# A change to a kernel

A Trainium2 kernel in raw Bass. Each change is traced through the code before it is run; then its result is given, and at the end why.

## The inputs

The reference program's inputs, by name, type and shape:

~~~text
x: float32 [12500, 32]
src: int32 [400000]
dst: int32 [400000]
edge_attr_4: float32 [400000, 4]
edge_attr_8: float32 [400000, 8]
L0_gnn_W1: float32 [8, 64]
L0_gnn_b1: float32 [64]
L0_gnn_W2: float32 [64, 64]
L0_gnn_b2: float32 [64]
L0_gnn_W3: float32 [64, 256]
L0_gnn_b3: float32 [256]
L0_gnn_Ws: float32 [8, 8]
L0_gnn_Wv: float32 [8, 8]
L1_gnn_attn_w: float32 [64]
~~~

## The kernel

This version passes the check below. Parts that the changes do not touch are left out, as marked.

~~~python
from contextlib import ExitStack
import concourse.bass as bass
from concourse import mybir
ALU = mybir.AluOpType
ACT = mybir.ActivationFunctionType
AX = mybir.AxisListType.X
F32 = mybir.dt.float32
I32 = mybir.dt.int32
P = 128
N, D = 12500, 32
E = 400000
# ... lines 12 to 32 stand in the diff
BLOCKS = T // BT
PAIRS = BLOCKS // 2
assert BLOCKS == 2 * PAIRS + 1
NBATCH = 4
# ... lines 37 to 49 stand in the diff
    scan1 = nc.dram_tensor("scan1", (E, SW), F32, kind="Internal").ap()
    table = nc.dram_tensor("table", (N, TW), F32, kind="Internal").ap()
    starts = nc.dram_tensor("starts", (E, 1), F32, kind="Internal").ap()
    scan0_v = scan0.rearrange("(p t) d -> p t d", p=P)
# ... lines 54 to 57 left out
    with ExitStack() as ctx:
        def sb(name, shape, dt=F32):
            return ctx.enter_context(nc.sbuf_tensor(name, shape, dt))
        def pb(name, shape):
            return ctx.enter_context(nc.psum_tensor(name, shape, F32))
        def sem(name):
            return ctx.enter_context(nc.semaphore(name))
        w1s = sb("w1s", [2 * NB, P])
        b1s = sb("b1s", [P, 1])
        w2s = sb("w2s", [P, P])
        b2s = sb("b2s", [P, 1])
# ... lines 69 to 75 stand in the diff
        xts = big[0:D, 0:N].rearrange("d (j p) -> d j p", j=NJ)
        pen = big[:, 0:T]
        fill = big[:, T:2 * T]
        filled = big[:, 2 * T:3 * T]
        spare = big[:, 3 * T:4 * T]
        dstf = sb("dstf", [P, T])
        keep = sb("keep", [P, T])
# ... lines 83 to 98 stand in the diff
        def msgs(m, tiles):
            return msgs_f[:, m * CT * D:m * CT * D + tiles * D].rearrange("p (d t) -> p d t", t=tiles)
        sums = [sums_f[:, i * CT * D:(i + 1) * CT * D].rearrange("p (t d) -> p t d", d=D) for i in range(2)]
        state = sb("state", [P, D])
# ... lines 103 to 117 stand in the diff
        start_i = sb("start_i", [P, NJ], I32)
        deg = sb("deg", [P, NJ])
        has = sb("has", [P, NJ])
# ... lines 121 to 136 left out
        agg1 = msgs_f[:, 0:NJ * SW].rearrange("p (j w) -> p j w", j=NJ)
        h1 = sums_f[:, 0:NJ * TW].rearrange("p (j w) -> p j w", j=NJ)
        tval = sb("tval", [P, NJ])
# ... lines 140 to 146 stand in the diff
        acc_f = [msgs_f[:, i * TW * BT:(i + 1) * TW * BT] for i in range(2)]
        decay_f = msgs_f[:, 2 * TW * BT:3 * TW * BT]
# ... lines 149 to 151 left out
        hid = pb("hid", [P, 2, 512])
        tpw = [pb(f"tpw{i}", [P, 3 * 512]) for i in range(2)]
        def tpw_v(b):
            return tpw[b][:, 0:GT * NTP].rearrange("p (t c) -> p t c", t=GT)
# ... lines 156 to 177 stand in the diff
        edge_row_in, edge_row_out = sem("edge_row_in"), sem("edge_row_out")
        edge_new_ready = sem("edge_new_ready")
        batch_in = [[sem(f"batch{l}_in{i}") for i in range(NBATCH)] for l in range(2)]
        h1_ready, table_out, starts_out = sem("h1_ready"), sem("table_out"), sem("starts_out")
        fill_in, out_ready, out_stored = sem("fill_in"), sem("out_ready"), sem("out_stored")
        idx1_in = [sem(f"idx1_in{i}") for i in range(2)]
        ring_in = [sem(f"ring_in{i}") for i in range(2)]
        ring_used, block_step, exp_ready, row0_ready = sem("ring_used"), sem("block_step"), sem("exp_ready"), sem("row0_ready")
        run_ready, run_stored = sem("run_ready"), [sem(f"run_stored{i}") for i in range(2)]
        decay_ready = sem("decay_ready")
        added, scanned1 = sem("added"), sem("scanned1")
        block = ctx.enter_context(nc.Block())
        @block.sync
        def _(sp):
# ... lines 192 to 194 left out
            for k in range(2):
                sp.dma_start(idx1[:, k, :], src[:, k * BT:(k + 1) * BT]).then_inc(idx1_in[k], 16)
            sp.dma_start(rad[:, 0:HALF, :], radial_t[:, 0:HALF * HC]).then_inc(rad_in[0], 16)
            for half in range(2):
                units = slice(half * HR, (half + 1) * HR)
                sp.dma_start(b1s[units, :], b1).then_inc(weights_in, 16)
                sp.dma_start(b2s[units, :], b2).then_inc(weights_in, 16)
            sp.wait_ge(blocks_cleared, 2)
            for half in range(2):
                units = slice(half * HR, (half + 1) * HR)
# ... lines 205 to 210 stand in the diff
            sp.dma_start(w3s[HR:HR + 1, :], b3).then_inc(w3_in, 16)
            sp.wait_ge(cleared, 3)
            sp.dma_start(big[:, 0:4 * T], sh).then_inc(edges_in, 16)
            sp.dma_start(sums_f[:, 0:T].bitcast(I32), dst_v).then_inc(edges_in, 16)
            sp.dma_start(rad[:, HALF:SLOTS, :], radial_t[:, HALF * HC:SLOTS * HC]).then_inc(rad_in[1], 16)
            sp.dma_start(starts_v, msgs_f[:, 0:T]).then_inc(starts_zeroed, 16)
            sp.dma_start(firsts_r[:, :], dst_edges[0:1, :].to_broadcast([TW, P])).then_inc(edges_in, 16)
            sp.dma_start(lasts_r[:, :], dst_edges[1:2, :].to_broadcast([TW, P])).then_inc(edges_in, 16)
            sp.dma_start(wselfs[:, :], w_self).then_inc(x_in, 16)
            sp.dma_start(attns[:, :], attn.to_broadcast([P, 2 * D])).then_inc(x_in, 16)
            sp.dma_start(xs[0:NP_, :, :], x.rearrange("(p j) d -> p j d", p=NP_)).then_inc(x_in, 16)
            def refill(it):
# ... lines 223 to 233 stand in the diff
                sp.wait_ge(sums_ready, it + 1)
                sp.dma_start(scan0_v[:, bass.ds(it * CT, CT), :], sums[m]).then_inc(sums_stored[m], 16)
            refill(0)
            with sp.Fori(0, ITERS // 2 - 1) as pair:
                for m in range(2):
                    refill(pair * 2 + m + 1)
                    store_sums(pair * 2 + m, m)
# ... lines 241 to 252 stand in the diff
                             h1[0:NP_, b * BJ:(b + 1) * BJ, :]).then_inc(table_out, 16)
            sp.wait_ge(starts_out, 16 * NJ)
            sp.wait_ge(self_ready, -(-NJ // SJ))
            sp.dma_start(fill, starts_v).then_inc(fill_in, 16)
            def next_block(b, pair, k):
                sp.wait_ge(ring_in[k], pair * (16 * BT) + 16 * BT)
                sp.dma_start(idx1[:, k, :], src[:, bass.ds(b * BT + 2 * BT, BT)]).then_inc(idx1_in[k], 16)
# ... lines 260 to 273 left out
            sp.wait_ge(idx_in[1], 16 * (ITERS + 1))
            sp.wait_ge(rad_in[1], 16 * (ITERS + 1))
            sp.wait_ge(idx1_in[1], 16 * (PAIRS + 1))
        @block.gpsimd
        def _(pool):
            def gather(dest, source, index):
                return pool.indirect_dma_start(out=dest, out_offset=None, in_=source,
                                               in_offset=bass.IndirectOffsetOnAxis(ap=index, axis=0))
            def scatter(dest, source, index):
# ... lines 283 to 295 stand in the diff
                pool.nop(nofuse=True)
                for t in range(BT):
                    gather(ring[:, k, t, :], table[:, :], idx1[:, k, t:t + 1]).then_inc(ring_in[k], 16)
            def patch(scan, width, layer):
                gather(edge_row[:, 0:width], scan[:, :], first_i[:, :]).then_inc(edge_row_in, 16)
                pool.wait_ge(edge_new_ready, layer + 1)
                scatter(scan[:, :], edge_new[:, 0:width], first_i[:, :]).then_inc(edge_row_out, 16)
                pool.wait_ge(edge_row_out, 16 * (layer + 1))
            def gather_nodes(agg, scan, layer):
# ... lines 305 to 320 stand in the diff
                               base=0, pattern=[[-1, P]], channel_multiplier=1).then_inc(ident_ready, 1)
            pool.wait_ge(masks_ready, 1)
            pool.wait_ge(sums_stored[0], 16 * (ITERS // 2 + 2))
            pool.wait_ge(sums_stored[1], 16 * (ITERS // 2 + 1))
# ... lines 325 to 338 left out
            pool.wait_ge(run_stored[1], 16 * (PAIRS + 1))
            patch(scan1, SW, 1)
# ... lines 341 to 378 stand in the diff
                pe.wait_ge(to_pe, turns[0])
                pe.transpose(out_ap, in_ap, ident[0:size, 0:size]).then_inc(from_pe, 1)
# ... lines 381 to 385 left out
            pe.wait_ge(tpw_used, LAST + 3)
            for j in range(NJ):
                bank, at = j // SJ, j % SJ
                bank_ap = hid[:, 0, :] if bank == 6 else tpw[bank // 3][:, (bank % 3) * 512:(bank % 3 + 1) * 512]
                mm = pe.matmul(bank_ap[0:NP_, at * D:(at + 1) * D], xts[:, j, :], wselfs[:, :],
                               start=True, stop=True)
                if at == SJ - 1 or j == NJ - 1:
                    mm.then_inc(self_ready, 1)
# ... lines 394 to 396 left out
            turn(hid[0:TW, 1, P:2 * P], ends[:, 1, :], P)
            turn(hid[:, 1, 0:TW], cr[5][:, :], TW)
# ... lines 399 to 464 stand in the diff
                               ACT.Copy).then_inc(keep8_ready, 1)
            def collect(it, m, before, tiles):
                act.wait_ge(scanned, it + 2)
# ... lines 468 to 497 stand in the diff
                act.wait_ge(to_act, turns[0])
                act.activation(out_ap, in_ap, function).then_inc(from_act, 1)
# ... lines 500 to 523 left out
        def _(dve):
            done = [0]
            def link(ins):
                done[0] += 1
                ins.then_inc(vec_step, 1)
                dve.wait_ge(vec_step, done[0])
# ... lines 530 to 536 left out
            dve.memset(w1s[:, :], 0.0).then_inc(blocks_cleared, 1)
            dve.memset(w2s[:, :], 0.0).then_inc(blocks_cleared, 1)
            dve.memset(w3s[:, :], 0.0).then_inc(cleared, 1)
# ... lines 540 to 560 stand in the diff
            dve.memset(keep[:, 0:1], 0.0)
            link(dve.tensor_tensor(keep[:, 1:T], dstf[:, 1:T], dstf[:, 0:T - 1], ALU.is_equal))
            link(dve.tensor_copy(enter[:, :], keep[:, 0:T:CT]))
# ... lines 564 to 623 stand in the diff
                                         op0=ALU.mult, op1=ALU.add).then_inc(entered, 1)
            def scan(it, m, part, tiles):
                piece = msgs_f[:, m * CT * D + part * PIECE * tiles:m * CT * D + (part + 1) * PIECE * tiles]
                if part == 0:
                    dve.wait_ge(entered, it + 1)
                    dve.wait_ge(keep8_ready, it + 1)
# ... lines 630 to 671 stand in the diff
            link(dve.tensor_tensor(cont_r[:, 1:P], firsts_r[:, 1:P], lasts_r[:, 0:P - 1], ALU.is_equal))
            link(dve.tensor_tensor(chain_r[:, :], firsts_r[:, :], lasts_r[:, :], ALU.is_equal))
# ... lines 674 to 676 left out
            link(dve.tensor_scalar(msgs_f[:, 0:T], dstf[:, :], dstf[:, 0:1], 0.0, ALU.is_equal, ALU.add,
                                   accum_out=fcount[:, :]))
            dve.scalar_tensor_tensor(out=first_i[:, :], in0=fcount[:, :], scalar=-1.0, in1=bases[:, 0:1],
                                     op0=ALU.add, op1=ALU.add).then_inc(masks_ready, 1)
            def carry_sums(width):
# ... lines 682 to 688 left out
                dve.sem_inc(to_pe, 1)
                turned()
            carry_sums(D)
# ... lines 692 to 700 stand in the diff
            link(dve.tensor_tensor(deg[:, :], upto[1][:, 1:], upto[1][:, 0:NJ], ALU.subtract))
# ... lines 702 to 707 left out
            for bank in range(-(-NJ // SJ)):
# ... lines 709 to 711 left out
                part = xs[0:NP_, bank * SJ:bank * SJ + cols, :].rearrange("p j d -> p (j d)")
# ... lines 713 to 754 left out
            def softmax_block(b, pair, k):
# ... lines 756 to 785 left out
                first = acc[k][:, :, 0]
# ... lines 787 to 833 left out
            for b in range(NBATCH):
# ... lines 835 to 840 left out
                layernorm(xs[0:NP_, js, :]).then_inc(out_ready, 1)
                dve.wait_ge(out_ready, b + 1)
def kernel(**inputs):
# ... lines 844 to 846 left out
    get = {k: np.asarray(a) for k, a in inputs.items()}
# ... lines 848 to 881 stand in the diff
            for k, a in arrays.items()]
    args.append(nc.dram_tensor("out_nodes", (N, D), F32, kind="ExternalOutput").ap())
    build(nc, *args)
    r = run_bass_kernel_spmd(nc, [arrays], core_ids=[0])
    nodes = r.results[0]["out_nodes"]
    return np.concatenate([nodes[:, 0:MUL], nodes[:, MUL:].reshape(N, 3, MUL).transpose(0, 2, 1).reshape(N, 3 * MUL)],
                          axis=1)
~~~

## The check

Each version is built for the chip and then run in the instruction-level simulator with its race detector on. The run must end, and the outputs must be finite and agree with the reference within bounds. A version can fail by a data race, a semaphore race, a deadlock, NaN or inf, wrong values, a read of memory that it has not written, or a refusal by the build. The simulator fills memory that was never written with NaN and refuses most reads of bytes that still belong to an earlier tile.

## Change 1, to the kernel above

~~~diff
--- before.py
+++ after.py
@@ -12,21 +12,25 @@
 T = E // P
 MUL, NB, HR = 8, 8, 64
 NTP = 4 * MUL * MUL
-GT = 5
+GT = 6
 GC = GT * P
 HC = GC // 2
-SLOTS = 6
+SLOTS = 4
 HALF = SLOTS // 2
 ITERS = T // (GT * SLOTS)
 CT = SLOTS * GT
 PIECE = 8
 LAST = ITERS * SLOTS
-LAST_T = ITERS * SLOTS * GT
-assert LAST_T + GT == T and ITERS % 2 == 0 and SLOTS % 2 == 0 and D // PIECE < SLOTS
+LAST_T = ITERS * CT
+REST = T - LAST_T
+XW = 3 * MUL + 3 * MUL
+NC = 6
+assert 0 < REST <= GT and ITERS % 2 == 0 and SLOTS % 2 == 0 and D // PIECE == SLOTS
 NP_, NJ = 125, 100
 FIRSTS = 800
 ROW = E // FIRSTS
-assert NP_ * NJ == N and ITERS >= NJ + 1
+SEARCHES = 103
+assert NP_ * NJ == N and NJ + 2 <= SEARCHES < ITERS and SEARCHES % 2 == 1
 TW = D + 1
 SW = D + 2
 BT = 25
@@ -37,13 +41,13 @@
 BJ = NJ // NBATCH
 SJ = 512 // D
 TPAD = (ITERS + 1) * SLOTS * GT
-assert (BLOCKS + 1) * BT <= TPAD
+SPAD = max(TPAD, (BLOCKS + 1) * BT)
 ABSENT = 1 << 20
 BLOCK_STEPS = 6
 BIG = 1.0e30
 EPS = 1e-5
-def build(nc, x, x_t, src, dst, dst_firsts, dst_edges, sh, radial_t, w1, b1, w2, b2, w3, b3, w_self,
-          attn, base, out):
+def build(nc, x, x_wide, x_t, src, dst, dst_firsts, dst_edges, sh, radial_t, w1, b1, w2, b2, w3, b3, w_self,
+          attn, base, nodes, out):
     dst_v = dst.rearrange("(p t) -> p t", p=P)
     dst_rows = dst.rearrange("(r c) -> r c", c=ROW)
     scan0 = nc.dram_tensor("scan0", (E, D), F32, kind="Internal").ap()
@@ -69,7 +73,7 @@
         w3s = sb("w3s", [P, NTP])
         wselfs = sb("wselfs", [D, D])
         attns = sb("attns", [P, 2 * D])
-        bases = sb("bases", [P, 2])
+        bases = sb("bases", [P, 1])
         ident = sb("ident", [P, P])
         big = sb("big", [P, TPAD * 4])
         sh_v = big[:, :].rearrange("p (t k) -> p t k", k=4)
@@ -83,16 +87,14 @@
         xs = sb("xs", [P, NJ, D])
         idx = sb("idx", [P, SLOTS, GT], I32)
         rad = sb("rad", [2 * NB, SLOTS, HC])
-        sh0 = sb("sh0", [P, SLOTS * GT])
-        rows = sb("rows", [P, SLOTS, GT, D])
+        rows = sb("rows", [P, SLOTS, GT, XW])
         hid1 = sb("hid1", [P, HC])
         hid2 = sb("hid2", [P, 2, GC])
-        amps = sb("amps", [P, 2, 2, GT, 3 * MUL])
-        bprod = sb("bprod", [P, GT, 3, MUL])
-        PA = GT * MUL * 3 * MUL
-        prod = sb("prod", [P, 2 * PA])
-        red = sb("red", [P, 2, HALF * GT, 3 * MUL])
-        tmp = sb("tmp", [P, HALF * GT, D])
+        bprod = sb("bprod", [P, HALF * GT, 3, MUL])
+        prod_f = sb("prod", [P, 2 * GT * NC * MUL * MUL])
+        prod = prod_f[:, :].rearrange("p (b t j u w) -> p b t j u w", b=2, j=NC, u=MUL, w=MUL)
+        red = sb("red", [P, CT, NC, MUL])
+        tmp = sb("tmp", [P, CT, 3, MUL])
         msgs_f = sb("msgs", [P, 120 * D])
         sums_f = sb("sums", [P, 120 * D])
         keep8 = sb("keep8", [P, 2, PIECE * CT])
@@ -103,15 +105,14 @@
         enter = sb("enter", [P, ITERS + 1])
         firsts = sb("firsts", [P, FIRSTS], I32)
         junk = sb("junk", [P, FIRSTS])
-        node_a = sb("node_a", [P, 1])
-        node_b = sb("node_b", [P, 1])
-        acc_a = sb("acc_a", [P, 1])
-        acc_b = sb("acc_b", [P, 1])
-        acc_c = sb("acc_c", [P, 1])
+        nodes_s = sb("nodes_s", [P, SEARCHES + 1])
+        firsts_less = sb("firsts_less", [P, SEARCHES + 1])
+        junk_row = sb("junk_row", [P, ROW])
+        half_firsts = sb("half_firsts", [P, 1])
         row_i = sb("row_i", [P, 1], I32)
         dst_row = sb("dst_row", [P, ROW], I32)
-        rows_all = sb("rows_all", [P, ITERS])
-        cnt_all = sb("cnt_all", [P, ITERS])
+        rows_all = [sb(f"rows_all{i}", [P, NJ + 1]) for i in range(2)]
+        cnt_all = sb("cnt_all", [P, SEARCHES])
         upto = [sb(f"upto{i}", [P, NJ + 1]) for i in range(2)]
         end_f = sb("end_f", [P, NJ])
         end_i = sb("end_i", [P, NJ], I32)
@@ -140,7 +141,7 @@
         v = [sb(f"v{i}", [P, BJ, D]) for i in range(3)]
         q = [sb(f"q{i}", [P, BJ]) for i in range(6)]
         idx1 = sb("idx1", [P, 2, BT], I32)
-        ring = sb("ring", [P, 2, BT, TW])
+        ring = prod_f[:, 0:2 * BT * TW].rearrange("p (k t w) -> p k t w", k=2, w=TW)
         score = sb("score", [P, 2, BT])
         diff = sb("diff", [P, 2, BT])
         acc = [msgs_f[:, i * TW * BT:(i + 1) * TW * BT].rearrange("p (f t) -> p f t", t=BT) for i in range(2)]
@@ -156,22 +157,19 @@
         weights_in, w3_in, edges_in, x_in = sem("weights_in"), sem("w3_in"), sem("edges_in"), sem("x_in")
         cleared, w3_scaled, starts_zeroed = sem("cleared"), sem("w3_scaled"), sem("starts_zeroed")
         blocks_cleared = sem("blocks_cleared")
-        row_cleared = sem("row_cleared")
         ident_base, ident_ready = sem("ident_base"), sem("ident_ready")
         idx_in = [sem(f"idx_in{i}") for i in range(2)]
         rad_in = [sem(f"rad_in{i}") for i in range(2)]
-        rows_in = [sem(f"rows_in{i}") for i in range(SLOTS)]
-        hid1_psum, hid1_ready = sem("hid1_psum"), sem("hid1_ready")
-        hid2_psum, hid2_ready = sem("hid2_psum"), sem("hid2_ready")
+        rows_in = [sem(f"rows_in{i}") for i in range(2)]
+        layers_done, hid_ready = sem("layers_done"), sem("hid_ready")
         tpw_ready, tpw_used = sem("tpw_ready"), sem("tpw_used")
-        sh0_ready, amp_ready = sem("sh0_ready"), sem("amp_ready")
-        prod_a_ready, tmp0_ready = sem("prod_a_ready"), sem("tmp0_ready")
         bprod_ready, b_ready = sem("bprod_ready"), sem("b_ready")
-        red_ready, m0_ready, tmp_ready = sem("red_ready"), sem("m0_ready"), sem("tmp_ready")
-        m1_ready, sums_ready, sums_stored = sem("m1_ready"), sem("sums_ready"), [sem(f"sums_stored{i}") for i in range(2)]
+        red_ready, scaled, msgs_ready = sem("red_ready"), sem("scaled"), sem("msgs_ready")
+        sums_ready, sums_stored = sem("sums_ready"), [sem(f"sums_stored{i}") for i in range(2)]
         entered = sem("entered")
         keep_ready, keep8_ready, scanned = sem("keep_ready"), sem("keep8_ready"), sem("scanned")
-        search_step, row_ready, dst_row_in = sem("search_step"), sem("row_ready"), sem("dst_row_in")
+        firsts_counted, row_ready, dst_row_in = sem("firsts_counted"), sem("row_ready"), sem("dst_row_in")
+        row_counted = sem("row_counted")
         vec_step, masks_ready, nodes_ready = sem("vec_step"), sem("masks_ready"), sem("nodes_ready")
         to_pe, from_pe, to_act, from_act = sem("to_pe"), sem("from_pe"), sem("to_act"), sem("from_act")
         x_t_in, self_ready = sem("x_t_in"), sem("self_ready")
@@ -205,6 +203,7 @@
                 sp.dma_start(w1s[half * NB:(half + 1) * NB, units], w1).then_inc(weights_in, 16)
                 sp.dma_start(w2s[units, units], w2).then_inc(weights_in, 16)
             sp.dma_start(bases[:, :], base).then_inc(weights_in, 16)
+            sp.dma_start(nodes_s[:, :], nodes).then_inc(weights_in, 16)
             sp.dma_start(firsts[:, :], dst_firsts.to_broadcast([P, FIRSTS])).then_inc(weights_in, 16)
             sp.wait_ge(cleared, 1)
             sp.dma_start(w3s[0:HR, :], w3).then_inc(w3_in, 16)
@@ -223,11 +222,10 @@
                 for h in range(2):
                     nxt = it * (SLOTS * GT) + (SLOTS + h * HALF) * GT
                     at = it * (SLOTS * HC) + (SLOTS + h * HALF) * HC
-                    for k in range(h * HALF, (h + 1) * HALF):
-                        sp.wait_ge(rows_in[k], it * (16 * GT) + 16 * GT)
+                    sp.wait_ge(rows_in[h], it * (16 * GT * HALF) + 16 * GT * HALF)
                     sp.dma_start(idx[:, h * HALF:(h + 1) * HALF, :],
                                  src[:, bass.ds(nxt, HALF * GT)]).then_inc(idx_in[h], 16)
-                    sp.wait_ge(hid1_psum, it * SLOTS + (h + 1) * HALF)
+                    sp.wait_ge(layers_done, it * SLOTS + (h + 1) * HALF)
                     sp.dma_start(rad[:, h * HALF:(h + 1) * HALF, :],
                                  radial_t[:, bass.ds(at, HALF * HC)]).then_inc(rad_in[h], 16)
             def store_sums(it, m):
@@ -241,12 +239,10 @@
             refill(ITERS - 1)
             for m in range(2):
                 store_sums(ITERS - 2 + m, m)
-            sp.wait_ge(m1_ready, 2 * ITERS + 1)
-            sp.wait_ge(amp_ready, SLOTS + LAST + 1)
-            sp.wait_ge(bprod_ready, SLOTS + LAST + 1)
+            sp.wait_ge(msgs_ready, ITERS + 1)
             sp.dma_start(xts, x_t).then_inc(x_t_in, 16)
             sp.wait_ge(sums_ready, ITERS + 1)
-            sp.dma_start(scan0_v[:, LAST_T:T, :], sums[0][:, 0:GT, :]).then_inc(sums_stored[0], 16)
+            sp.dma_start(scan0_v[:, LAST_T:T, :], sums[0][:, 0:REST, :]).then_inc(sums_stored[0], 16)
             for b in range(NBATCH):
                 sp.wait_ge(h1_ready, b + 1)
                 sp.dma_start(table_v[:, b * BJ:(b + 1) * BJ, :],
@@ -283,13 +279,19 @@
                 return pool.indirect_dma_start(out=dest, in_=source, in_offset=None,
                                                out_offset=bass.IndirectOffsetOnAxis(ap=index, axis=0),
                                                bounds_check=E - 1, oob_is_err=False)
-            def gather_group(it, k):
-                pool.wait_ge(bprod_ready, it * SLOTS + k + 1)
-                pool.wait_ge(amp_ready, it * SLOTS + k + 1)
-                pool.wait_ge(idx_in[k // HALF], it * 16 + 16)
+            def gather_tiles(k):
+                for t in range(GT):
+                    gather(rows[:, k, t, :], x_wide[:, :], idx[:, k, t:t + 1]).then_inc(rows_in[k // HALF], 16)
+            def gather_again(it, k):
+                pool.wait_ge(tpw_used, it * SLOTS + k - 1)
+                if k % HALF == 0:
+                    pool.wait_ge(idx_in[k // HALF], it * 16 + 16)
                 pool.nop(nofuse=True)
-                for t in range(GT):
-                    gather(rows[:, k, t, :], x[:, :], idx[:, k, t:t + 1]).then_inc(rows_in[k], 16)
+                gather_tiles(k)
+            def gather_dst_row(it):
+                pool.wait_ge(row_ready, it + 1)
+                pool.nop(nofuse=True)
+                gather(dst_row[:, :], dst_rows[:, :], row_i[:, :]).then_inc(dst_row_in, 16)
             def gather_block(b, pair, k):
                 pool.wait_ge(ring_used, b + 1)
                 pool.wait_ge(idx1_in[k], pair * 16 + 16)
@@ -305,16 +307,21 @@
                 for j in range(NJ):
                     gather(agg[:, j, :], scan[:, :], end_i[:, j:j + 1])\
                         .then_inc(batch_in[layer][j // BJ], 16)
-            pool.memset(row_i[:, :], 0).then_inc(row_cleared, 1)
-            pool.wait_ge(row_cleared, 1)
-            with pool.Fori(0, ITERS) as it:
+            for k in range(SLOTS):
+                if k % HALF == 0:
+                    pool.wait_ge(idx_in[k // HALF], 16)
+                gather_tiles(k)
+                if k == 2:
+                    gather_dst_row(0)
+            with pool.Fori(1, SEARCHES) as it:
                 for k in range(SLOTS):
-                    gather_group(it, k)
-                    if k == HALF - 1:
-                        pool.wait_ge(row_ready, it + 1)
-                        pool.nop(nofuse=True)
-                        gather(dst_row[:, :], dst_rows[:, :], row_i[:, :]).then_inc(dst_row_in, 16)
-            gather_group(ITERS, 0)
+                    gather_again(it, k)
+                    if k == 2:
+                        gather_dst_row(it)
+            with pool.Fori(SEARCHES, ITERS) as it:
+                for k in range(SLOTS):
+                    gather_again(it, k)
+            gather_again(ITERS, 0)
             pool.memset(ident[:, :], 0.0).then_inc(ident_base, 1)
             pool.wait_ge(ident_base, 1)
             pool.affine_select(out=ident[:, :], in_=ident[:, :], compare_op=ALU.not_equal, fill=1.0,
@@ -341,38 +348,31 @@
             gather_nodes(agg1, scan1, 1)
         @block.tensor
         def _(pe):
-            def layer1(g, it, k):
-                pe.wait_ge(rad_in[k // HALF], it * 16 + 16)
-                pe.wait_ge(hid1_ready, g + 1)
-                pe.matmul(hid[:, 0, 0:HC], w1s[:, :], rad[:, k, :], start=True, stop=True).then_inc(hid1_psum, 1)
-            def layer2(g):
-                pe.wait_ge(hid1_ready, g + 2)
-                pe.wait_ge(hid2_ready, g + 1)
-                pe.nop(nofuse=True)
-                pe.matmul(hid[:, 1, 0:HC], w2s[:, :], hid1[:, :], start=True, stop=True).then_inc(hid2_psum, 1)
-            def layer3(g, b, tiles):
-                if tiles[0] == 0:
-                    pe.wait_ge(hid2_ready, g + 2)
-                    pe.wait_ge(tpw_used, g + 1)
-                for t in tiles:
-                    mm = pe.matmul(tpw_v(b)[:, t, :], hid2[:, b, t * P:(t + 1) * P], w3s[:, :],
-                                   start=True, stop=True)
-                if tiles[-1] == GT - 1:
-                    mm.then_inc(tpw_ready, 1)
-            pe.wait_ge(weights_in, 16 * 10)
+            def layer1(it, k):
+                if k % HALF == 0:
+                    pe.wait_ge(rad_in[k // HALF], it * 16 + 16)
+                pe.matmul(hid[:, 0, 0:HC], w1s[:, :], rad[:, k, :], start=True, stop=True).then_inc(layers_done, 1)
+            def layers(g, it, k):
+                pe.wait_ge(hid_ready, g + 1)
+                pe.matmul(hid[:, 1, 0:HC], w2s[:, :], hid1[:, :], start=True, stop=True)
+                layer1((it + 1) if k == SLOTS - 1 else it, (k + 1) % SLOTS)
+            def layer3(g, b):
+                pe.wait_ge(tpw_used, g + 1)
+                for t in range(GT):
+                    at = t % 2 * HC + t // 2 * P
+                    mm = pe.matmul(tpw_v(b)[:, t, :], hid2[:, b, at:at + P], w3s[:, :], start=True, stop=True)
+                mm.then_inc(tpw_ready, 1)
+            pe.wait_ge(weights_in, 16 * 11)
             pe.wait_ge(w3_scaled, 1)
-            layer1(0, 0, 0)
-            layer2(0)
+            layer1(0, 0)
+            layers(0, 0, 0)
+            layers(1, 0, 1)
             with pe.Fori(0, ITERS) as it:
                 for k in range(SLOTS):
                     g = it * SLOTS + k
-                    nxt = (it + 1) if k == SLOTS - 1 else it
-                    layer1(g + 1, nxt, (k + 1) % SLOTS)
-                    layer3(g, k % 2, range(0, 3))
-                    layer2(g + 1)
-                    layer3(g, k % 2, range(3, GT))
-            layer3(LAST, 0, range(0, 3))
-            layer3(LAST, 0, range(3, GT))
+                    layer3(g, k % 2)
+                    layers(g + 2, it + 1 if k + 2 >= SLOTS else it, (k + 2) % SLOTS)
+            layer3(LAST, 0)
             turns = [0]
             def turn(out_ap, in_ap, size):
                 turns[0] += 1
@@ -399,66 +399,37 @@
             turn(hid[:, 1, P:P + TW], cr[4][:, :], TW)
         @block.scalar
         def _(act):
-            steps = 6
             def silu1():
-                act.activation(hid1[:, :], hid[:, 0, 0:HC], ACT.Silu, bias=b1s[:, :]).then_inc(hid1_ready, 1)
-            def silu2(b, half):
-                units = slice(half * HR, (half + 1) * HR)
-                return act.activation(hid2[0:HR, b, half * HC:(half + 1) * HC], hid[units, 1, 0:HC], ACT.Silu,
-                                      bias=b2s[units, :])
-            def hidden(g, b, after=()):
-                act.wait_ge(hid1_psum, g + 1)
-                act.wait_ge(hid2_psum, g + 1)
-                silu1()
-                for part in after:
-                    part()
-                act.wait_ge(hid2_psum, g + 2)
-                silu2(b, 0)
-                silu2(b, 1).then_inc(hid2_ready, 1)
-            def spread_sh0(tile, h):
-                act.activation(sh0[:, h * HALF * GT:(h + 1) * HALF * GT],
-                               sh_v[:, bass.ds(tile, HALF * GT), 0], ACT.Copy).then_inc(sh0_ready, 1)
-            def amplitudes(g, it, k, b, spread):
-                act.wait_ge(rows_in[k], it * (16 * GT) + 16 * GT)
-                act.wait_ge(tpw_used, g + 1)
-                act.wait_ge(sh0_ready, spread)
-                for t in range(GT):
-                    act.activation(amps[:, b, 1, t, :], rows[:, k, t, MUL:], ACT.Copy,
-                                   scale=sh0[:, k * GT + t:k * GT + t + 1])
-                act.activation(amps[:, b, 0, :, MUL:].rearrange("p t (c u) -> p t c u", c=2),
-                               rows[:, k, :, 0:MUL].unsqueeze(2).to_broadcast([P, GT, 2, MUL]),
-                               ACT.Copy).then_inc(amp_ready, 1)
+                return act.activation(hid1[:, :], hid[:, 0, 0:HC], ACT.Silu, bias=b1s[:, :])
+            def hidden(g, b):
+                act.wait_ge(layers_done, g + 2)
+                for half in range(2):
+                    units = slice(half * HR, (half + 1) * HR)
+                    act.activation(hid2[0:HR, b, half * HC:(half + 1) * HC], hid[units, 1, 0:HC], ACT.Silu,
+                                   bias=b2s[units, :])
+                silu1().then_inc(hid_ready, 1)
+            def count_firsts(it):
+                act.activation(junk[:, :], firsts[:, :], ACT.Sign, bias=nodes_s[:, bass.ds(it + 1, 1)], scale=-1.0,
+                               accum_out=firsts_less[:, bass.ds(it + 1, 1)]).then_inc(firsts_counted, 1)
+            def choose_row(it):
+                act.wait_ge(firsts_counted, it + 1)
+                act.nop(nofuse=True)
+                act.activation(row_i[:, :], firsts_less[:, bass.ds(it, 1)], ACT.Relu, bias=half_firsts[:, :],
+                               scale=0.5).then_inc(row_ready, 1)
+            def count_row(it):
+                act.wait_ge(dst_row_in, it * 16 + 16)
+                act.nop(nofuse=True)
+                act.activation(junk_row[:, :], dst_row[:, :], ACT.Sign, bias=nodes_s[:, bass.ds(it, 1)], scale=-1.0,
+                               accum_out=cnt_all[:, bass.ds(it, 1)]).then_inc(row_counted, 1)
             def search(it, k):
-                n = it * steps
                 if k == 0:
-                    act.wait_ge(search_step, n + 2)
-                    act.activation(junk[:, :], firsts[:, :], ACT.Sign, bias=node_a[:, :], scale=-1.0,
-                                   accum_out=acc_a[:, :]).then_inc(search_step, 1)
-                if k == 1:
-                    act.wait_ge(search_step, n + 3)
-                    act.activation(acc_c[:, :], acc_a[:, :], ACT.Copy, scale=0.5, bias=FIRSTS / 2 - 1.0)\
-                       .then_inc(search_step, 1)
+                    choose_row(it)
                 if k == 2:
-                    act.wait_ge(dst_row_in, it * 16 + 16)
-                    act.activation(junk[:, 0:ROW], dst_row[:, :], ACT.Sign, bias=node_b[:, :], scale=-1.0,
-                                   accum_out=acc_b[:, :]).then_inc(search_step, 1)
+                    count_row(it)
                 if k == 3:
-                    act.wait_ge(search_step, n + 5)
-                    act.activation(cnt_all[:, bass.ds(it, 1)], acc_b[:, :], ACT.Copy).then_inc(search_step, 1)
-                    act.activation(rows_all[:, bass.ds(it, 1)], acc_c[:, :], ACT.Relu)
-                    act.activation(row_i[:, :], acc_c[:, :], ACT.Relu).then_inc(row_ready, 1)
-                if k == 4:
-                    act.activation(node_b[:, :], node_a[:, :], ACT.Copy).then_inc(search_step, 1)
-                if k == 5:
-                    act.wait_ge(search_step, n + 7)
-                    act.activation(node_a[:, :], node_a[:, :], ACT.Copy, bias=1.0).then_inc(search_step, 1)
-            act.wait_ge(weights_in, 16 * 10)
-            act.activation(node_a[:, :], bases[:, 1:2], ACT.Copy).then_inc(search_step, 1)
-            act.activation(node_b[:, :], bases[:, 1:2], ACT.Copy).then_inc(search_step, 1)
-            act.wait_ge(edges_in, 16 * 4)
-            spread_sh0(0, 0)
+                    count_firsts(it)
+            act.wait_ge(weights_in, 16 * 11)
             act.wait_ge(cleared, 4)
-            act.wait_ge(keep_ready, 1)
             def spread_keep(it, m, tiles):
                 act.activation(keep8[:, m, 0:PIECE * tiles].rearrange("p (f t) -> p f t", t=tiles),
                                keep[:, bass.ds(it * CT, tiles)].unsqueeze(1).to_broadcast([P, PIECE, tiles]),
@@ -468,30 +439,32 @@
                 act.wait_ge(sums_stored[m], before * 16 + 16)
                 act.activation(sums[m][:, 0:tiles, :], msgs(m, tiles).rearrange("p d t -> p t d"), ACT.Copy)\
                    .then_inc(sums_ready, 1)
-            def iteration(it, m, before):
+            def iteration(it, m, before, searching):
                 for k in range(SLOTS):
                     g = it * SLOTS + k
-                    nxt, kn = ((it + 1) if k == SLOTS - 1 else it), (k + 1) % SLOTS
-                    parts = [lambda: amplitudes(g + 1, nxt, kn, kn % 2, nxt * 2 + 1 + kn // HALF)]
+                    hidden(g + 2, k % 2)
                     if k == 1:
-                        parts.insert(0, lambda: spread_sh0(it * (SLOTS * GT) + HALF * GT, 1))
-                    if k == 2:
-                        parts.append(lambda: spread_keep(it, m, CT))
-                    if k == SLOTS - 2:
-                        parts.insert(0, lambda: spread_sh0(it * (SLOTS * GT) + SLOTS * GT, 0))
-                    parts.append(lambda: search(it, k))
+                        spread_keep(it, m, CT)
+                    if searching:
+                        search(it, k)
                     if k == SLOTS - 1 and before is not None:
-                        parts.append(lambda: collect(it - 1, 1 - m, before, CT))
-                    hidden(g + 1, kn % 2, parts)
-            hidden(0, 0, [lambda: amplitudes(0, 0, 0, 0, 1)])
-            iteration(0, 0, None)
-            with act.Fori(0, ITERS // 2 - 1) as pair:
-                iteration(pair * 2 + 1, 1, pair)
-                iteration(pair * 2 + 2, 0, pair)
-            iteration(ITERS - 1, 1, ITERS // 2 - 1)
+                        collect(it - 1, 1 - m, before, CT)
+            act.wait_ge(layers_done, 1)
+            silu1().then_inc(hid_ready, 1)
+            hidden(0, 0)
+            hidden(1, 1)
+            act.wait_ge(keep_ready, 1)
+            iteration(0, 0, None, True)
+            with act.Fori(0, SEARCHES // 2) as pair:
+                iteration(pair * 2 + 1, 1, pair, True)
+                iteration(pair * 2 + 2, 0, pair, True)
+            with act.Fori(SEARCHES // 2, ITERS // 2 - 1) as pair:
+                iteration(pair * 2 + 1, 1, pair, False)
+                iteration(pair * 2 + 2, 0, pair, False)
+            iteration(ITERS - 1, 1, ITERS // 2 - 1, False)
             collect(ITERS - 1, 1, ITERS // 2 - 1, CT)
-            spread_keep(ITERS, 0, GT)
-            collect(ITERS, 0, ITERS // 2, GT)
+            spread_keep(ITERS, 0, REST)
+            collect(ITERS, 0, ITERS // 2, REST)
             turns = [0]
             def apply(out_ap, in_ap, function):
                 turns[0] += 1
@@ -540,21 +513,18 @@
             dve.memset(msgs_f[:, :], 0.0).then_inc(cleared, 1)
             dve.memset(big[:, 4 * T:4 * TPAD], 0.0).then_inc(cleared, 1)
             link(dve.memset(hid2[:, :, :], 0.0))
-            dve.memset(hid2[HR:HR + 1, :, :], 1.0).then_inc(cleared, 1)
-            dve.sem_inc(bprod_ready, SLOTS)
-            dve.sem_inc(amp_ready, SLOTS)
+            dve.memset(hid2[HR:HR + 1, :, :], 1.0)
+            dve.memset(half_firsts[:, :], FIRSTS / 2.0 - 1.0)
+            dve.memset(firsts_less[:, 0:1], 0.0).then_inc(cleared, 1)
+            dve.sem_inc(firsts_counted, 1)
             dve.sem_inc(tpw_used, 2)
-            dve.sem_inc(row_ready, 1)
-            dve.sem_inc(hid1_ready, 1)
-            dve.sem_inc(hid2_ready, 1)
-            dve.sem_inc(hid2_psum, 1)
             for m in range(2):
                 dve.sem_inc(sums_stored[m], 16)
             dve.sem_inc(ring_used, 2)
             for k in range(2):
                 dve.sem_inc(run_stored[k], 16)
             dve.wait_ge(w3_in, 32)
-            w110 = w3s[:, 0:3 * MUL * MUL].rearrange("p (w u) -> p w u", w=MUL)[:, :, 0:MUL]
+            w110 = w3s[:, 0:MUL * MUL]
             dve.tensor_scalar(w110, w110, 1.0 / 3.0 ** 0.5, None, ALU.mult).then_inc(w3_scaled, 1)
             dve.wait_ge(edges_in, 16 * 4)
             link(dve.tensor_copy(dstf[:, :], sums_f[:, 0:T].bitcast(I32)))
@@ -564,60 +534,59 @@
             link(dve.memset(keep[:, 0:T:CT], 0.0))
             dve.sem_inc(keep_ready, 1)
             dve.wait_ge(starts_zeroed, 16)
-            def bsum(g, it, k, b):
-                dve.wait_ge(rows_in[k], it * (16 * GT) + 16 * GT)
+            def bsum(n, it, h, count=HALF):
+                slots, tiles = slice(h * HALF, h * HALF + count), count * GT
+                dve.wait_ge(rows_in[h], it * (16 * GT * HALF) + 16 * tiles)
                 dve.tensor_tensor(
-                    bprod[:, :, :, :], rows[:, k, :, MUL:].rearrange("p t (i u) -> p t i u", i=3),
-                    sh_v[:, bass.ds(g * GT, GT), 1:4].unsqueeze(3).to_broadcast([P, GT, 3, MUL]),
+                    bprod[:, 0:tiles, :, :],
+                    rows[:, slots, :, 3 * MUL:].rearrange("p k t (i u) -> p (k t) i u", i=3),
+                    sh_v[:, bass.ds(n * (HALF * GT), tiles), 1:4].unsqueeze(3).to_broadcast([P, tiles, 3, MUL]),
                     ALU.mult).then_inc(bprod_ready, 1)
-            def bsum_end(g, b):
-                dve.wait_ge(bprod_ready, g + SLOTS + 1)
-                dve.tensor_reduce(amps[:, b, 0, :, 0:MUL], bprod[:, :, :, :].rearrange("p t i u -> p t u i"),
-                                  AX, ALU.add).then_inc(b_ready, 1)
-            def products(g, b):
+            def bsum_end(n, h, count=HALF):
+                slots, tiles = slice(h * HALF, h * HALF + count), count * GT
+                dve.wait_ge(bprod_ready, n + 1)
+                dve.tensor_reduce(rows[:, slots, :, 0:MUL].rearrange("p k t u -> p (k t) u"),
+                                  bprod[:, 0:tiles, :, :].rearrange("p t i u -> p t u i"), AX, ALU.add)\
+                   .then_inc(b_ready, 1)
+            def products(g, k, b, n):
                 w = tpw_v(b)
+                if k % HALF == 0:
+                    dve.wait_ge(b_ready, n + 1)
                 dve.wait_ge(tpw_ready, g + 1)
-                dve.wait_ge(amp_ready, g + SLOTS + 1)
-                dve.wait_ge(b_ready, g + 1)
                 dve.tensor_tensor(
-                    prod[:, 0:PA].rearrange("p (t w u) -> p t w u", t=GT, w=MUL),
-                    w[:, :, 0:3 * MUL * MUL].rearrange("p t (w u) -> p t w u", w=MUL),
-                    amps[:, b, 0, :, :].unsqueeze(2).to_broadcast([P, GT, MUL, 3 * MUL]),
-                    ALU.mult).then_inc(prod_a_ready, 1)
+                    prod[:, b, :, 0:3, :, :],
+                    w[:, :, 0:3 * MUL * MUL].rearrange("p t (c u w) -> p t c u w", c=3, u=MUL),
+                    rows[:, k, :, 0:3 * MUL].rearrange("p t (c u) -> p t c u", c=3).unsqueeze(4)
+                    .to_broadcast([P, GT, 3, MUL, MUL]),
+                    ALU.mult)
                 dve.tensor_tensor(
-                    prod[:, PA:].rearrange("p (t i w u) -> p t i w u", t=GT, i=3, w=MUL),
-                    w[:, :, 3 * MUL * MUL:].rearrange("p t (w u) -> p t w u", w=MUL).unsqueeze(2)
+                    prod[:, b, :, 3:NC, :, :],
+                    w[:, :, 3 * MUL * MUL:].rearrange("p t (u w) -> p t u w", u=MUL).unsqueeze(2)
                     .to_broadcast([P, GT, 3, MUL, MUL]),
-                    amps[:, b, 1, :, :].rearrange("p t (i u) -> p t i u", i=3).unsqueeze(3)
+                    rows[:, k, :, 3 * MUL:].rearrange("p t (i u) -> p t i u", i=3).unsqueeze(4)
                     .to_broadcast([P, GT, 3, MUL, MUL]),
                     ALU.mult).then_inc(tpw_used, 1)
-            def reduce(g, at):
+            def reduce(g, k):
                 dve.wait_ge(tpw_used, g + 3)
-                dve.tensor_reduce(red[:, :, at:at + GT, :].rearrange("p h t c -> p h (t c)"),
-                                  prod[:, :].rearrange("p (h n u) -> p h n u", h=2, u=MUL),
-                                  AX, ALU.add).then_inc(red_ready, 1)
-            def messages(g, n, m, chunk, tile, sh_tile, tiles):
-                c = red[:, 0, 0:tiles, :].rearrange("p t (w c) -> p t w c", c=3)
-                dve.wait_ge(red_ready, g + 1)
-                dve.tensor_tensor(
-                    tmp[:, 0:tiles, MUL:].rearrange("p t (i w) -> p t i w", i=3),
-                    c[:, :, :, 1].unsqueeze(2).to_broadcast([P, tiles, 3, MUL]),
-                    sh_v[:, bass.ds(sh_tile, tiles), 1:4].unsqueeze(3).to_broadcast([P, tiles, 3, MUL]),
-                    ALU.mult).then_inc(tmp_ready, 1)
-                dve.tensor_tensor(
-                    tmp[:, 0:tiles, 0:MUL], c[:, :, :, 2],
-                    sh_v[:, bass.ds(sh_tile, tiles), 0:1].to_broadcast([P, tiles, MUL]),
-                    ALU.mult).then_inc(tmp0_ready, 1)
-                dve.wait_ge(tmp_ready, n + 1)
-                dve.tensor_tensor(msgs(m, chunk)[:, MUL:, tile:tile + tiles].rearrange("p d t -> p t d"), tmp[:, 0:tiles, MUL:],
-                                  red[:, 1, 0:tiles, :], ALU.add).then_inc(m1_ready, 1)
-                dve.wait_ge(tmp0_ready, n + 1)
-                dve.tensor_tensor(msgs(m, chunk)[:, 0:MUL, tile:tile + tiles].rearrange("p d t -> p t d"), tmp[:, 0:tiles, 0:MUL],
-                                  c[:, :, :, 0], ALU.add).then_inc(m0_ready, 1)
-            def carry_in(it, m, halves, tiles):
+                return dve.tensor_reduce(red[:, k * GT:(k + 1) * GT, :, :].rearrange("p t j w -> p (t j) w"),
+                                         prod[:, k % 2, :, :, :, :].rearrange("p t j u w -> p (t j) w u"), AX, ALU.add)
+            def messages(it, m, tile, tiles):
+                sh1 = sh_v[:, bass.ds(tile, tiles), 1:4].unsqueeze(3).to_broadcast([P, tiles, 3, MUL])
+                sh0 = sh_v[:, bass.ds(tile, tiles), 0:1].to_broadcast([P, tiles, 4 * MUL])
+                out_t = msgs(m, tiles).rearrange("p d t -> p t d")
+                dve.wait_ge(red_ready, it + 1)
+                dve.tensor_tensor(tmp[:, 0:tiles, :, :],
+                                  red[:, 0:tiles, 1, :].unsqueeze(2).to_broadcast([P, tiles, 3, MUL]), sh1, ALU.mult)
+                by_sh0 = red[:, 0:tiles, 2:NC, :].rearrange("p t j w -> p t (j w)")
+                dve.tensor_tensor(by_sh0, by_sh0, sh0, ALU.mult).then_inc(scaled, 1)
+                dve.wait_ge(scaled, it + 1)
+                dve.tensor_tensor(out_t[:, :, MUL:].rearrange("p t (i w) -> p t i w", i=3), tmp[:, 0:tiles, :, :],
+                                  red[:, 0:tiles, 3:NC, :], ALU.add)
+                dve.tensor_tensor(out_t[:, :, 0:MUL], red[:, 0:tiles, 0, :], red[:, 0:tiles, 2, :],
+                                  ALU.add).then_inc(msgs_ready, 1)
+            def carry_in(it, m, tiles):
                 first = msgs(m, tiles)[:, :, 0]
-                dve.wait_ge(m0_ready, halves)
-                dve.wait_ge(m1_ready, halves)
+                dve.wait_ge(msgs_ready, it + 1)
                 dve.wait_ge(scanned, it + 1)
                 dve.scalar_tensor_tensor(out=first, in0=msgs(1 - m, CT)[:, :, CT - 1],
                                          scalar=enter[:, bass.ds(it, 1)], in1=first,
@@ -630,42 +599,44 @@
                 ins = dve.tensor_tensor_scan(piece, keep8[:, m, 0:PIECE * tiles], piece, 0.0, ALU.mult, ALU.add)
                 if (part + 1) * PIECE == D:
                     ins.then_inc(scanned, 1)
-            def groups(it, m, behind):
+            def groups(it, m, behind, ahead=HALF):
                 for k in range(SLOTS):
                     g = it * SLOTS + k
-                    nxt, kn = ((it + 1) if k == SLOTS - 1 else it), (k + 1) % SLOTS
-                    products(g, k % 2)
-                    bsum(g + 1, nxt, kn, kn % 2)
-                    reduce(g, (k % HALF) * GT)
-                    bsum_end(g + 1, kn % 2)
+                    h = k // HALF
+                    products(g, k, k % 2, it * 2 + h)
+                    if k % HALF == HALF - 1:
+                        bsum(it * 2 + h + 1, it + 1 if h else it, 1 - h, ahead if h else HALF)
+                    if k == 0 and behind is not None:
+                        carry_in(behind, 1 - m, CT)
+                    red_k = reduce(g, k)
+                    if k % HALF == HALF - 1:
+                        bsum_end(it * 2 + h + 1, 1 - h, ahead if h else HALF)
                     if behind is not None:
-                        if k == 0:
-                            carry_in(behind, 1 - m, behind * 2 + 2, CT)
-                        elif k <= D // PIECE:
-                            scan(behind, 1 - m, k - 1, CT)
-                    if k % HALF == HALF - 1:
-                        h = k // HALF
-                        messages(g, it * 2 + h, m, CT, h * HALF * GT, it * CT + h * HALF * GT, HALF * GT)
+                        scan(behind, 1 - m, k, CT)
+                    if k == SLOTS - 1:
+                        red_k.then_inc(red_ready, 1)
+                        messages(it, m, it * CT, CT)
             dve.sem_inc(scanned, 1)
-            bsum(0, 0, 0, 0)
+            bsum(0, 0, 0)
             bsum_end(0, 0)
             groups(0, 0, None)
             with dve.Fori(0, ITERS // 2 - 1) as pair:
                 groups(pair * 2 + 1, 1, pair * 2)
                 groups(pair * 2 + 2, 0, pair * 2 + 1)
-            groups(ITERS - 1, 1, ITERS - 2)
-            products(LAST, 0)
-            carry_in(ITERS - 1, 1, 2 * ITERS, CT)
+            groups(ITERS - 1, 1, ITERS - 2, 1)
+            products(LAST, 0, 0, 2 * ITERS)
+            carry_in(ITERS - 1, 1, CT)
             for part in range(D // PIECE):
                 scan(ITERS - 1, 1, part, CT)
-            reduce(LAST, 0)
-            messages(LAST, 2 * ITERS, 0, GT, 0, LAST_T, GT)
-            carry_in(ITERS, 0, 2 * ITERS + 1, GT)
+            reduce(LAST, 0).then_inc(red_ready, 1)
+            dve.wait_ge(sums_ready, ITERS - 1)
+            messages(ITERS, 0, LAST_T, REST)
+            carry_in(ITERS, 0, REST)
             for part in range(D // PIECE):
-                scan(ITERS, 0, part, GT)
+                scan(ITERS, 0, part, REST)
             dve.wait_ge(scanned, ITERS + 2)
             dve.wait_ge(sums_ready, ITERS + 1)
-            link(dve.tensor_copy(state[:, :], msgs(0, GT)[:, :, GT - 1]))
+            link(dve.tensor_copy(state[:, :], msgs(0, REST)[:, :, REST - 1]))
             link(dve.tensor_copy(keep[:, 0:T:CT], enter[:, :]))
             dve.sem_inc(to_pe, 1)
             link(dve.memset(cont_r[:, 0:1], 0.0))
@@ -692,9 +663,12 @@
             dve.wait_ge(edge_row_in, 16)
             dve.tensor_tensor(edge_new[:, 0:D], edge_row[:, 0:D], hid[:, 1, 0:D], ALU.add)\
                .then_inc(edge_new_ready, 1)
-            dve.wait_ge(search_step, 2 + 6 * ITERS)
+            dve.wait_ge(row_counted, SEARCHES)
             link(dve.tensor_scalar(upto[0][:, :], cnt_all[:, 1:NJ + 2], 0.5, ROW / 2.0, ALU.mult, ALU.add))
-            link(dve.scalar_tensor_tensor(out=upto[1][:, :], in0=rows_all[:, 0:NJ + 1], scalar=float(ROW),
+            link(dve.tensor_scalar(rows_all[0][:, :], firsts_less[:, 1:NJ + 2], 0.5, FIRSTS / 2.0 - 1.0,
+                                   ALU.mult, ALU.add))
+            link(dve.tensor_scalar(rows_all[1][:, :], rows_all[0][:, :], 0.0, None, ALU.max))
+            link(dve.scalar_tensor_tensor(out=upto[1][:, :], in0=rows_all[1][:, :], scalar=float(ROW),
                                           in1=upto[0][:, :], op0=ALU.mult, op1=ALU.add))
             link(dve.tensor_scalar(end_i[:, :], upto[1][:, 1:], -1.0, 0.0, ALU.add, ALU.max))
             dve.sem_inc(nodes_ready, 1)
@@ -848,34 +822,31 @@
     def features(a):
         return np.concatenate([a[..., 0:MUL]] + [a[..., MUL + i::3] for i in range(3)], axis=-1)
     x, src, dst = features(get["x"]), get["src"], get["dst"]
-    src_t = np.zeros((P, TPAD), src.dtype)
+    src_t = np.zeros((P, SPAD), src.dtype)
     src_t[:, 0:T] = src.reshape(P, T)
     radial = np.zeros((NB, TPAD, P), get["edge_attr_8"].dtype)
     radial[:, 0:T, :] = get["edge_attr_8"].reshape(P, T, NB).transpose(2, 1, 0)
-    radial_t = radial.reshape(NB, TPAD // GT, 2, HC).transpose(2, 0, 1, 3)
+    radial_t = radial.reshape(NB, TPAD // GT, GT // 2, 2, P).transpose(3, 0, 1, 2, 4)
+    x_wide = np.concatenate([np.zeros_like(x[:, 0:MUL]), x[:, 0:MUL], x], axis=1)
     def columns(w):
-        w = w.reshape(-1, 4, MUL, MUL).transpose(0, 1, 3, 2)
-        first = np.stack([w[:, 1], w[:, 2], w[:, 0]], axis=2)
-        parts = [a.reshape(a.shape[0], -1) for a in (first, w[:, 3])]
-        return np.concatenate(parts, axis=1)
+        return np.concatenate([w[:, i * MUL * MUL:(i + 1) * MUL * MUL] for i in (1, 2, 0, 3)], axis=1)
     w_self = np.zeros((D, D), get["L0_gnn_Ws"].dtype)
     w_self[0:MUL, 0:MUL] = get["L0_gnn_Ws"]
     for i in range(3):
         at = slice(MUL + i * MUL, MUL + (i + 1) * MUL)
         w_self[at, at] = get["L0_gnn_Wv"]
-    base = np.zeros((P, 2), np.float32)
-    base[:, 0] = [p * T for p in range(P)]
-    base[:, 1] = [p * NJ - 0.5 for p in range(P)]
+    base = np.array([[p * T] for p in range(P)], np.float32)
+    nodes = np.array([[p * NJ - 0.5 + j for j in range(-1, SEARCHES)] for p in range(P)], np.float32)
     edges = dst.reshape(P, T)
     arrays = dict(
-        x=x, x_t=x.reshape(NP_, NJ, D).transpose(2, 1, 0), src=src_t, dst=dst,
+        x=x, x_wide=x_wide, x_t=x.reshape(NP_, NJ, D).transpose(2, 1, 0), src=src_t, dst=dst,
         dst_firsts=dst.reshape(FIRSTS, ROW)[:, 0].reshape(1, FIRSTS),
         dst_edges=np.stack([edges[:, 0], edges[:, T - 1]]),
         sh=get["edge_attr_4"].reshape(P, 4 * T), radial_t=radial_t.reshape(2 * NB, TPAD // GT * HC),
         w1=get["L0_gnn_W1"], b1=get["L0_gnn_b1"].reshape(HR, 1), w2=get["L0_gnn_W2"],
         b2=get["L0_gnn_b2"].reshape(HR, 1), w3=columns(get["L0_gnn_W3"]),
         b3=columns(get["L0_gnn_b3"].reshape(1, NTP)), w_self=w_self,
-        attn=features(get["L1_gnn_attn_w"].reshape(2, D)).reshape(1, 2 * D), base=base)
+        attn=features(get["L1_gnn_attn_w"].reshape(2, D)).reshape(1, 2 * D), base=base, nodes=nodes)
     arrays = {f"in_{k}": np.ascontiguousarray(a) for k, a in arrays.items()}
     nc = bacc.Bacc("TRN2", target_bir_lowering=False, num_devices=1)
     args = [nc.dram_tensor(k, a.shape, mybir.dt.from_np(a.dtype), kind="ExternalInput").ap()
~~~

### Trace

**1. Hunks in order.**
- Constants: GT=6, SLOTS=4, ITERS=130, CT=24, LAST=520, LAST_T=3120, REST=5, TPAD=3144, SPAD=3150.
- Buffers: `rows` is 48 wide. `prod` holds two halves. `bprod`, `red` and `tmp` grow. `amps` and `sh0` go. `ring` becomes a view of `prod_f`.
- Search: `nodes_s`, `firsts_less`, `junk_row`, `half_firsts`; 103 searches.
- Semaphores: `layers_done`, `hid_ready`, `scaled`, `msgs_ready`, `firsts_counted`, `row_counted`; `rows_in` per half.
- SP: an extra DMA and new refill waits. Pool: new gathers. PE, ACT, DVE: new pipelines. Host: new layouts.

**2. Shapes and space.** T=3125 = 130·24+5, so every assert holds. `tpw` takes 6·256 = 1536 columns, exactly three banks, and each 256-column output stays in one bank. `hid` uses 384 of 512 columns. The visible SBUF growth is about 2030 floats, near 8 KB: `prod` +2688, `ring` −1650, `junk_row` +500, smaller ones around them. The visible buffers sum to about 195 KB against about 208 KiB usable. Some allocations are left out, so the total cannot be formed.

**3. PE and ACT start.** `layer1(0,0)` gives `layers_done`=1, and `silu1` gives `hid_ready`=1. `layers(0)` gives 2. `hidden(0,0)` waits 2, fills `hid2` half 0 and gives `hid_ready`=2. `layers(1)` gives 3, then `hidden(1,1)` gives `hid_ready`=3. Does `layer3(0)` know `hid2` is ready? `layers(1)` already waited `hid_ready`≥2 on the same queue, which covers it. `hidden(2,0)` waits `layers_done`≥4. That increment follows `layer3(0)`, and the Trainium skill (TensorE page) says matmuls complete in program order, so overwriting `hid2` is ordered. Bank 0 and bank 1 of `hid` alternate fully: PE writes both, then ACT reads both.

**4. PE end.** The increments total 3+520 = 523, and `hidden(521)` waits 523. `layers(521,130,1)` needs `rad_in[1]`≥131·16; one initial load plus 130 refills supply it. The last slice ends at 524·384, the width of `radial_t`.

**5. Rows.** Is slot k free when regathered? `gather_again` waits `tpw_used`≥g−1. The initial 2 plus products up to g−4 give g−1, so it is free. `bsum_end` writes `rows[..., 0:8]` before those products. At it=1, k=0 the wait is 3, met after products(0). `rows_in[h]` receives 12·16 = 192 per trip. `bsum` and `refill` wait for whole totals, and the next round cannot start before the refill. The last wait, 130·192+96, matches the six gathers of slot 0. No partial count passes.

**6. B sums.** `bprod_ready` and `b_ready` count n+1. For k=1, `bsum(2it+1,it,1)` needs slots 2 and 3, whose gathers need, of the products, only earlier ones. For k=3, next-trip slots 0 and 1 likewise. The last `products(LAST,0,0,260)` waits 261, equal to 1+2·130. `sh_v` tiles 3120 to 3125 lie inside the zeroed pad.

**7. Deadlock through search.** Pool waits `row_ready`≥it+1 before slot 3. ACT raises it at k=0, after the previous trip's `collect`. That collect needs `scanned` from DVE at k=3 of the previous trip, which needs only slots 0 and 1 of this one. SP stores sums(it−1) before refill(it+1); the collect of it−1 needs data of refill(it), already issued. No cycle forms.

**8. Search values.** `choose_row(0)` reads the zeroed `firsts_less[0]`, giving row 399, in range. `count_firsts(it)` writes column it+1 and raises the count to it+2; `choose_row(it)` waits it+1. Columns reach 103, width 104. `nodes_s[1]` is p·100−0.5. ACT covers 0, 1..102 = 103 searches, as does Pool. Row reuse: `count_row` waited for the gather before `row_i` changes. `upto` uses 0.5S+399 clamped at 0, and 0.5S+250; right. The 11 weight DMAs match 176. `half_firsts` precedes the fourth `cleared`.

**9. Products.** `x_wide` is zeros, x0, x0, vectors. `columns` orders weight blocks 1,2,0,3 as (u w). `red` then holds block1·b, block2·x0, block0·x0 and block3·xvec. Messages form `red0+red2·sh0` and `red1·sh1+red3..5·sh0`, equal to the old algebra. `w110` is the first 64 columns. Tile parity in `radial_t` matches `at = t % 2 * HC + t // 2 * P`. Each multiplication has one PSUM input, and each operand merges to at most three free dimensions.

**10. DVE hazards.** `reduce` waits `tpw_used`≥g+3, its own products. `red_k.then_inc` is attached after later instructions are emitted; it names the reduce itself, and `messages` waits it+1. The `scaled` wait separates both inputs from the two adds. The VectorE page warns that a same-engine read-after-write needs a semaphore; each adjacent one has it.

**11. msgs and keep8 reuse.** Does DVE overwrite `msgs(m)` while ACT collects it−2? Products of group 4it+3 need PE, which needs `hidden(4it+3)`, issued by ACT after that collect. The tail has no such chain, but `dve.wait_ge(sums_ready, ITERS - 1)` supplies it. `keep8[m]` is rewritten after the collect that waited for its scan.

**12. Tail.** `enter` has 131 entries. `carry_in(130)` waits `scanned`≥131 and `msgs_ready`≥131, both reached. The `xts` load waits `msgs_ready`≥131; ACT no longer reads `sh_v`. `ring` fits in 4608 floats, and Pool reaches it only after `masks_ready`, behind the last reduce. `src` width 3150 covers the last index block.

**13. Weighing.** No fault was found. The riskiest new access is the final `messages` write over `msgs(0)`, closed by `dve.wait_ge(sums_ready, ITERS - 1)`. Remaining doubts are the unseen part of the SBUF total, the late `then_inc`, and the dynamic `accum_out`. The forecast is a pass.

Verdict before the run: it passes the check (chance of passing: 80 in 100).

### Result

The version passed the check. It also gave the right result on a Trainium2 chip.

## Why change 1 passed

A near version failed with a data race:

~~~text
RaceCondition: Single-core race (core 0)
WRITE(msgs) without proper synchronization with prior op READ(msgs) which is Activation instruction #2135, but this WRITE is only synchronized with Activation instructions through #2131.
Prior Instruction I-2263 : ACT Activation wait:S[sums_stored0]>=1040 out=[dt.float32@sums_set:[[3840, 128], [1, 768]]] in=[dt.float32@msgs_set:[[3840, 128], [1, 24], [24, 32]], 0, 1, 0] func=ActivationFunctionType.Copy  update:S[sums_ready]++1
[cut]
~~~

From that version to this one:

~~~diff
--- before.py
+++ after.py
@@ -630,4 +630,5 @@
                 scan(ITERS - 1, 1, part, CT)
             reduce(LAST, 0).then_inc(red_ready, 1)
+            dve.wait_ge(sums_ready, ITERS - 1)
             messages(ITERS, 0, LAST_T, REST)
             carry_in(ITERS, 0, REST)
~~~

The place most likely to break is the tail call `messages(ITERS, 0, LAST_T, REST)`. It writes `msgs(0)`, which ACT's collect(128) still reads.

Inside the loop, `messages(it, ...)` follows products of group 4it+3. These need `layers(4it+4)`, which waits for `hid_ready` 4it+5, raised by hidden(4it+3). ACT runs that after collect(it-2), and ACT is strict FIFO (skill page).

The tail uses group 520. PE passes layers(521) before `layer3(LAST, 0)`, so it needs only `hid_ready` 522, raised by hidden(520). In ACT's last iteration hidden(521) comes later and collect(128) after it, so nothing on that path covers the read.

The near version's message names this read: `sums_stored0>=1040` is 64·16+16, the wait of collect(128, 0, 64), with a [24, 32] input. The write is synchronized only through #2131, before #2135. The write is not named by line; the differing line makes tail `messages` the likely one.

`dve.wait_ge(sums_ready, ITERS - 1)` waits for 129. Collects 0 to 128 raise it to exactly that.

The old kernel had cover: collect was among the `parts` run before `silu2`, and `layer3` waited on `hid2_ready`.

The deciding rule, that reuse must be ordered after the last read's completion, comes from the code and the message. This version also ran correctly on the chip.

The trace in hindsight. The forecast was right. Step 11 decided it: it found that "The tail has no such chain" and closed the gap with the `sums_ready` wait, the line that the near version lacks. Step 6 is false where it says "tiles 3120 to 3125 lie inside the zeroed pad": the pad starts at 4·3125, so only tile 3125 is padding, and 3120 to 3124 are real edges. The accesses stay in bounds, so the verdict is untouched. The doubts of step 13, the SBUF total that rested on left-out allocations, the late `then_inc` and the dynamic `accum_out`, are settled for this version by the build, the simulator and the chip run.

To carry over. When a software pipeline is reshaped so that one engine runs further ahead, recheck the epilogue's buffer reuse separately: find which increment proves that the last reader has finished, since the chain that covers the loop may stop one group short there.
